# A change to a kernel

A Trainium2 kernel in Tile. Each change is traced through the code before it is run; then its result is given, and at the end why.

## The inputs

From the reference program:

~~~python
kernel_name = 'mk_recurrent_d1_jaxref_r2_1e5ea2'
~~~

The reference program's inputs, by name, type and shape:

~~~text
L0_attn_x: float32 [16, 1024, 512]
L0_attn_W_el: float32 [512, 24]
L0_attn_b_el: float32 [24]
L0_attn_W_le: float32 [24, 512]
L0_attn_b_le: float32 [512]
L0_ffn_router_w: float32 [8, 512]
L0_ffn_expert_weights: float32 [8, 512, 512]
~~~

## The kernel

This version passes the check below. Parts that the changes do not touch are left out, as marked.

~~~python
import math
from contextlib import ExitStack
import concourse.bass as bass
import concourse.tile as tile
from concourse import mybir
from concourse._compat import with_exitstack
F32 = mybir.dt.float32
BF16 = mybir.dt.bfloat16
U32 = mybir.dt.uint32
U16 = mybir.dt.uint16
I32 = mybir.dt.int32
AF = mybir.ActivationFunctionType
ALU = mybir.AluOpType
AX = mybir.AxisListType
ET = mybir.EngineType
P = 128
PSUM = bass.MemoryType.PSUM
DRAM = bass.MemoryType.DRAM
NPAIR = 28
W0, W1, BIAS, MEAN, SCALE, TOKEN, BITS, META = range(8)
ENTRY = META
IN_RANGE = "worked out on the chip from counts that add up to the number of tokens"
def pairs_of(ne=8):
    near = [(a, (a + d) % ne) for d in range(1, ne // 2) for a in range(ne)]
    return [tuple(sorted(k)) for k in near] + [(a, a + ne // 2) for a in range(ne // 2)]
# ... lines 26 to 39 left out
):
    nc = tc.nc
    E = x.shape[-1]
    H = E // 2
    NE = expert_w.shape[0]
    L = w_lat.shape[2] - NE
    KC = E // P
    TPT = 4
    BLK = TPT * P
    xf = x.rearrange("b s e -> (b s) e")
    of = out.rearrange("b s e -> (b s) e")
    N = xf.shape[0]
    NT = N // P
    NB = N // BLK
    EPS = 1e-5
    X = L + NE
    Q = E // 4
    XQ = X + Q
    WY = 2 * XQ
    C = X
    NREST = NPAIR - 1
    NPURE = NT - NREST
    NITEM = 2 * NREST + NE - 1
    SOON = 80
    PARTS_OF = (30, NPURE - 30)
    assert PARTS_OF[0] <= SOON - NREST
    const = ctx.enter_context(tc.tile_pool(name="const", bufs=1))
    bt = ctx.enter_context(tc.tile_pool(name="bt", bufs=1))
    dram = ctx.enter_context(tc.tile_pool(name="dram", bufs=1, space=DRAM))
    lists = dram.tile([NPAIR * N, ENTRY], I32, name="lists")
    yd = dram.tile([N, E], F32, name="yd")
    ed = dram.tile([NITEM * P, E], F32, name="ed")
    ident = const.tile([P, P], F32, name="ident")
    ident_b = const.tile([P, P], BF16, name="ident_b")
    wle3 = const.tile([96, E], BF16, name="wle3")
    w_sb = const.tile([P, NE, KC, E], F32, name="w_sb")
    small = ctx.enter_context(tc.tile_pool(name="small", bufs=3))
    mid = ctx.enter_context(tc.tile_pool(name="mid", bufs=1))
    p1c = ctx.enter_context(tc.tile_pool(name="p1c", bufs=1))
    ps_g = ctx.enter_context(tc.tile_pool(name="ps_g", bufs=2, space=PSUM))
    own = ctx.enter_context(tc.tile_pool(name="own", bufs=1))
    p1 = ExitStack()
    xin = p1.enter_context(tc.tile_pool(name="xin", bufs=5))
    front = p1.enter_context(tc.tile_pool(name="front", bufs=2))
    work = p1.enter_context(tc.tile_pool(name="work", bufs=2))
    sp = p1.enter_context(tc.tile_pool(name="sp", bufs=1))
    cs = sp.tile([P, X + Q], F32, name="cs")
    cd = sp.tile([P, X + Q], F32, name="cd")
    cm = sp.tile([P, 2, H + X], F32, name="cm")
    negb = p1c.tile([P, L], F32, name="negb")
    tri = p1c.tile([P, P], F32, name="tri")
    tri_b = p1c.tile([P, P], BF16, name="tri_b")
    ones_b = p1c.tile([P, P], BF16, name="ones_b")
    ones_f = p1c.tile([1, P], F32, name="ones_f")
    iota_e = p1c.tile([P, NE], F32, name="iota_e")
    cum = p1c.tile([P, NPAIR], BF16, name="cum")
    tok = p1c.tile([P, NT], I32, name="tok")
    eps = p1c.tile([P, 1], F32, name="eps")
    NR = 8 * NPAIR + NE
    ord_sb = p1c.tile([NPAIR, orders.shape[1]], F32, name="ord_sb")
    upto_o = ord_sb[:, 0:NPAIR]
    at = NPAIR
# ... lines 102 to 106 left out
    row_sb = p1c.tile([P, rows.shape[0]], F32, name="row_sb")
# ... lines 108 to 112 left out
    bit_i = p1c.tile([P, 32], I32, name="bit_i")
    ht_b = p1c.tile([TPT * L, TPT * 12], BF16, name="ht_b")
    def load_block(b: int):
        xt = xin.tile([P, TPT, E], F32, name="xt")
        nc.sync.dma_start(
            out=xt, in_=xf[b * BLK : (b + 1) * BLK, :].rearrange("(p j) e -> p j e", p=P)
        )
        return xt
    bas = w_sb[:, NE - 2, 0:2, :].rearrange("p a (b n) -> p (a b) n", b=2)
    gbas = w_sb[:, NE - 2, 2:4, :].rearrange("p a (b n) -> p (a b) n", b=2)
    wl = w_sb[0:96, NE - 3, 2, :]
    wh = w_sb[0:96, NE - 3, 3, :]
    lat = sp.tile([P, KC, X], F32, name="lat")
    ht = sp.tile([TPT * L, TPT * 12], F32, name="ht")
    scales = (2, 4, 8, 16, 32)
    lx = [math.log(sc) for sc in scales]
    NS, HW = len(scales), 2 * E // P
    head = sp.tile([P, HW], F32, name="head")
# ... lines 131 to 147 left out
    def constants():
        v, g = nc.vector, nc.gpsimd
        ki = sp.tile([P, KC + HW], I32, name="ki")
# ... lines 151 to 153 left out
        st.all = sp.tile([P, P], F32, name="all")
        st.own = sp.tile([P, P], F32, name="own")
# ... lines 156 to 159 left out
        kf = sp.tile([P, KC + HW], F32, name="kf")
        v.tensor_copy(kf, ki)
        st.wide = sp.tile([P, NS - 1, HW], F32, name="wide")
        st.part = sp.tile([P, NS - 1, HW], F32, name="part")
        for i, sc in enumerate(scales[:-1]):
            n = float(sc * sc)
            v.tensor_scalar(st.wide[:, i, :], kf[:, KC:], n, None, ALU.is_lt)
            v.tensor_scalar(st.part[:, i, :], st.wide[:, i, :], 1.0 / n, None, ALU.mult)
        n = float(NS)
        den = n * sum(x_ * x_ for x_ in lx) - sum(lx) ** 2
        st.slope = sp.tile([P, NS], F32, name="slope")
# ... lines 171 to 174 left out
    def arguments():
        v, kf = nc.vector, st.kf
        kr = sp.tile([P, KC], F32, name="kr")
        v.tensor_scalar(kr, kf, -1.0, float(E), ALU.mult, ALU.add)
        ka = sp.tile([P, KC], F32, name="ka")
        v.tensor_tensor(ka, kf, kr, ALU.min)
        v.tensor_scalar(ka, ka, 1.0 / E, 1e-8, ALU.mult, ALU.add)
        st.by1 = sp.tile([P, 2, KC], F32, name="by1")
        st.by0 = sp.tile([P, 2, KC], F32, name="by0")
# ... lines 184 to 188 left out
    def more_constants():
        v, g = nc.vector, nc.gpsimd
        g.iota(tok, pattern=[[BLK, NB], [1, TPT]], base=0, channel_multiplier=TPT)
        g.iota(ti, pattern=[[0, 1]], base=0, channel_multiplier=1)
        g.iota(qi, pattern=[[P, NITEM]], base=0, channel_multiplier=1)
        g.memset(ioff, 0)
        g.memset(ones_b, 1.0)
        g.memset(cum, 0.0)
        g.memset(ones_f, 1.0)
        for e in range(NE):
            g.memset(iota_e[:, e : e + 1], float(e))
    def setup():
        v = nc.vector
        cut = sp.tile([P, NS - 1, HW], F32, name="cut")
        sums = sp.tile([P, NS], F32, name="sums")
        every = head.unsqueeze(1)
        v.tensor_mul(cut, st.part, every.to_broadcast([P, NS - 1, HW]))
        v.tensor_reduce(sums[:, 0 : NS - 1], cut, AX.X, ALU.add)
        v.tensor_reduce(sums[:, NS - 1 :], head, AX.X, ALU.add)
# ... lines 208 to 213 left out
        above = sp.tile([P, NS, HW], F32, name="above")
# ... lines 215 to 219 left out
        cnt = sp.tile([P, NS], F32, name="cnt")
        v.tensor_reduce(cnt, above, AX.X, ALU.add)
        nc.tensor.matmul(pn, st.all, cnt, start=True, stop=True)
        ly = sp.tile([P, NS], F32, name="ly")
        v.tensor_scalar(ly, pn, 1.0, None, ALU.max)
        for py in pys:
            v.memset(py[:, 1, X + H : WY], 0.0)
        nc.scalar.activation(ly, ly, AF.Ln)
        nc.scalar.preload_act_table(AF.Sin)
        dim = sp.tile([P, 1], F32, name="dim")
        v.scalar_tensor_tensor(ly, ly, 1.0, st.slope, ALU.mult, ALU.mult, accum_out=dim)
        v.tensor_scalar(dim, dim, 1.0, 2.0, ALU.max, ALU.min)
        d2 = sp.tile([P, 1], F32, name="d2")
        v.tensor_scalar(d2, dim, 0.2, None, ALU.mult)
        arg = sp.tile([P, 2, KC], F32, name="arg")
        v.tensor_scalar(arg, st.by1, d2, dim, ALU.add, ALU.mult)
        v.tensor_add(arg, arg, st.by0)
        sn = sp.tile([P, 2, KC], F32, name="sn")
        nc.scalar.activation(sn, arg, AF.Sin)
        nc.scalar.preload_act_table_set("natural_log_exp_and_others")
        wp = sp.tile([P, 2, X], F32, name="wp")
        wt = sp.tile([P, KC, X], F32, name="wt")
# ... lines 242 to 244 left out
        gain = sp.tile([P, KC], F32, name="gain")
        v.tensor_mul(gain, sn[:, 0, :], sn[:, 1, :])
        for c in range(KC):
            n_ = Q if c < 2 else H
            v.tensor_scalar(
                gbas[:, c, 0:n_], bas[:, c, 0:n_], gain[:, c : c + 1], None, ALU.mult
# ... lines 251 to 268 left out
        spread(1)
        nc.scalar.copy(cs[:, X:], pys[0][:, 0, 0:Q])
        nc.scalar.copy(cd[:, X:], pys[0][:, 1, 0:Q])
        v.tensor_scalar(cs[:, L:X], wt[:, 0, L:], 0.25, None, ALU.mult)
        v.tensor_scalar(cd[:, L:X], wt[:, 1, L:], 0.25, None, ALU.mult)
        v.tensor_scalar(cm[:, :, H + L :], wt[:, 2:4, L:], 0.5, None, ALU.mult)
        spread(2)
        nc.scalar.copy(cm[:, :, 0:H], pys[1][:, :, 0:H])
        transpose(0)
        pw = ps_g.tile([P, 512], F32, name="pg")[:, 0 : KC * L].rearrange(
# ... lines 279 to 291 left out
        begin()
        nc.scalar.copy(cs[:, 0:L], pw[:, 0, :])
        nc.scalar.copy(cd[:, 0:L], pw[:, 1, :])
        nc.scalar.copy(cm[:, :, H : H + L], pw[:, 2:4, :])
        middle()
        transpose(1)
# ... lines 298 to 302 left out
    def setup_code():
        v = nc.vector
        term = sp.tile([96, E], BF16, name="term")
        def kept(k):
            r = slice(32 * k, 32 * k + 32)
            v.tensor_copy(
                by_turns(wle3[r, 0:H]), term[r, 0:H].rearrange("p (a q c) -> p a q c", a=2, c=C)
            )
            v.tensor_copy(wle3[r, H:E], term[r, H:E])
# ... lines 312 to 337 left out
    GT = 2 * TPT
    NG = NT // GT
    AHEAD_S, AHEAD_L = 11, 17
    PBUFS = AHEAD_S + 1
    RT = 2 * GT
    rounds = [(t, RT) for t in range(0, NT, RT)]
    xts = {}
    ps_t = p1.enter_context(tc.tile_pool(name="ps_t", bufs=2, space=PSUM))
    ps_y = p1.enter_context(tc.tile_pool(name="ps_y", bufs=2, space=PSUM))
    pys = [ps_y.tile([P, 2, 512], F32, name=f"py{i}", bufs=1) for i in range(2)]
    recs = [p1c.tile([P, 2 * GT, META], F32, name=f"rec{i}") for i in range(4)]
    rev = p1c.tile([P, NE], F32, name="rev")
    base_b = p1c.tile([1, NPAIR], BF16, name="base_b")
    ti = mid.tile([P, 1], I32, name="ti")
    tf = mid.tile([P, 1], F32, name="tf")
    qi = mid.tile([P, NITEM], I32, name="qi")
# ... lines 354 to 360 left out
    def total(g: int):
        k, j = groups[g // GT], g % GT
        if j == 0:
            k.sum = small.tile([P, GT], F32, name="sum")
            k.sq2 = small.tile([P, GT], F32, name="sq2")
        xr = xts[g // TPT][:, g % TPT, :]
        ps[g] = front.tile([P, H], F32, name="pp", bufs=PBUFS)
# ... lines 368 to 375 left out
    def level():
        while means:
            k, js = means.pop()
            nc.scalar.activation(k.rec[:, js, MEAN], k.sum[:, js], AF.Copy, scale=-4.0 / E)
    def spread(g: int):
        k, j = groups[g // GT], g % GT
        no = work.tile([P, E], BF16, name="no", bufs=2)
        nc.scalar.activation(
            no, xts[g // TPT][:, g % TPT, :], AF.Square, bias=k.sum[:, j : j + 1],
            scale=-float(E), accum_out=k.sq2[:, j : j + 1],
        )
    def scale(s: int, js=slice(0, 8)):
# ... lines 388 to 391 left out
        def made(name):
            return small.tile([P, GT], F32, name=name, bufs=2)[:, js]
        def a():
            o.ln = made("ln")
            nc.scalar.activation(o.ln, k.sq2[:, js], AF.Ln, bias=eps, scale=per)
            o.v = made("ln_v")
            nc.vector.tensor_scalar(o.v, k.sq2[:, js], -0.5 * per, -0.5 * EPS, ALU.mult, ALU.add)
        def b():
            nc.scalar.activation(o.ln, o.ln, AF.Exp, scale=-0.5)
            o.sq = made("ln_sq")
            nc.scalar.activation(o.sq, o.ln, AF.Square)
        def c():
            nc.vector.tensor_mul(o.v, o.sq, o.v)
            nc.vector.scalar_tensor_tensor(r, o.v, 1.5, o.ln, ALU.add, ALU.mult)
        return [a, b, c]
    def fold(g: int):
        k, j = groups[g // GT], g % GT
        xr = xts[g // TPT][:, g % TPT, :]
        p = ps.pop(g)
        sd = front.tile([P, H], F32, name="sd")
        nc.vector.scalar_tensor_tensor(
            sd[:, 0:Q], p[:, 0:Q], k.rec[:, j, MEAN : MEAN + 1], p[:, Q:H], ALU.add, ALU.add
        )
        nc.vector.tensor_sub(sd[:, Q:H], p[:, 0:Q], p[:, Q:H])
        m = front.tile([P, H], F32, name="mm")
        nc.vector.tensor_sub(m, xr[:, 0:H], xr[:, H:E])
        pms[g] = sd, m
    def transpose(g: int):
        pm = pms.pop(g)
        pt = ps_t.tile([P, KC, P], F32, name="pt")
        for c in range(KC):
            nc.tensor.transpose(pt[:, c, :], pm[c // 2][:, c % 2 * P : (c % 2 + 1) * P], ident)
        pmts[g] = front.tile([P, KC, P], F32, name="pmt", bufs=2)
        nc.scalar.copy(pmts[g], pt)
    def by_turns(a):
        return a.rearrange("p (q a c) -> p a q c", a=2, c=C)
    def y_room(g: int):
        b = g // TPT
        if g % TPT == 0:
            ybs[b] = work.tile([P, TPT, 2, WY], F32, name="yb", bufs=2)
        return ybs[b][:, g % TPT, :]
# ... lines 433 to 435 left out
        py = pys[g % 2]
# ... lines 437 to 451 left out
    def store(b: int):
        nc.sync.dma_start(
            out=yd[b * BLK : (b + 1) * BLK, :].rearrange("(p j) n -> p j n", p=P),
            in_=ybs[b].rearrange("p j h n -> p j (h n)")[:, :, 2 * X : 2 * X + E],
        )
    def take_ex(b: int, first: int = 0, past: int = TPT):
        s, a = b * TPT // GT, b * TPT % GT
        k = groups[s]
        if s % 2:
            k.ex = groups[s - 1].wide[:, GT:]
        elif a + first == 0:
            k.wide = small.tile([P, 2 * GT, X], F32, name="ex", bufs=2)
            k.ex = k.wide[:, 0:GT]
        to = k.ex[:, a + first : a + past]
        y = ybs[b][:, first:past]
        nc.vector.tensor_add(to, y[:, :, 0, 0:X], y[:, :, 0, X : 2 * X])
        nc.vector.tensor_add(to, to, y[:, :, 1, H : H + X])
    def code(s: int):
        k = groups[s]
        def bits():
            k.bits = small.tile([P, GT, L], BF16, name="bits", bufs=2)
            nc.vector.tensor_tensor(
                k.bits, k.ex[:, :, 0:L], negb.unsqueeze(1).to_broadcast([P, GT, L]), ALU.is_gt
            )
        def turn_bits(h):
            if h == 0:
                k.bt = small.tile([TPT * L, GT // TPT, P], BF16, name="bt", bufs=2)
            pg = ps_g.tile([P, 512], F32, name="pg")[0 : TPT * L, 0:P]
            nc.tensor.matmul(
                pg, k.bits[:, h : h + TPT, :].rearrange("p j l -> p (j l)"), ident_b, start=True, stop=True
            )
            nc.scalar.copy(k.bt[:, h // TPT, :], pg)
        def syndrome():
            pg = ps_g.tile([P, 512], F32, name="pg")[:, 0 : GT * 12]
            k.pg = pg.rearrange("p (j n) -> p j n", n=12)
            for h in range(GT // TPT):
                nc.tensor.matmul(
                    pg[:, h * TPT * 12 : (h + 1) * TPT * 12], k.bt[:, h, :], ht_b,
                    start=True, stop=True,
                )
        def correct():
            syn = small.tile([P, GT, 12], F32, name="syn")
            nc.vector.tensor_scalar(syn, k.pg, 0.5, None, ALU.is_gt)
            w = small.tile([P, GT], F32, name="w")
            nc.vector.tensor_reduce(w, syn, AX.X, ALU.add)
            fix = small.tile([P, GT, 12], BF16, name="fix")
# ... lines 498 to 503 left out
            worth = small.tile([P, GT, L], F32, name="worth", bufs=1)
# ... lines 505 to 518 left out
    def route(n: int):
        t0, S = rounds[n]
        SN = [P, S, NE]
        st = Group()
        def new(name, shape, dt=F32):
            full = [P, {S: 2 * GT}.get(shape[1], shape[1])] + list(shape[2:])
            made = small.tile(full, dt, name=name, bufs=4 if name == "dst" else 1)
            return made[:, 0 : shape[1]]
        def wide(a):
            return a.unsqueeze(2).to_broadcast(SN)
        rv = rev.unsqueeze(1).to_broadcast(SN)
        v = nc.vector
        def begin():
            s, j = t0 // GT, t0 % GT
            st.ex = groups[s].wide[:, j : j + S]
            st.rec = recs[(t0 // (2 * GT)) % 4][:, t0 % (2 * GT) : t0 % (2 * GT) + S, :]
            st.mx = st.m1 = new("mx", [P, S])
            v.tensor_reduce(st.mx, st.ex[:, :, L:X], AX.X, ALU.max)
            v.tensor_copy(st.rec.bitcast(I32)[:, :, TOKEN], tok[:, t0 : t0 + S])
        def shift():
            st.pb = new("pb", SN)
            v.tensor_tensor(st.pb, st.ex[:, :, L:X], wide(st.mx), ALU.subtract)
            nc.scalar.activation(st.pb, st.pb, AF.Exp)
        def total():
            st.sm = new("sm", [P, S])
            st.den = new("den", [P, S])
            st.ch = small.tile([P, 2, S], F32, name="ch", bufs=1)
            st.wt = small.tile([P, 2, S], F32, name="wt2", bufs=1)
            v.tensor_reduce(st.sm, st.pb, AX.X, ALU.add)
        def largest(src, hot):
            def b():
                st.eq = new("eq", SN)
                v.tensor_tensor(st.eq, src(), wide(st.mx), ALU.is_equal)
            def d():
                st.at = new("at" + hot, [P, S])
                setattr(st, "at" + hot, st.at)
                v.tensor_reduce(st.at, st.eq, AX.X, ALU.max)
            def e():
                setattr(st, hot, new(hot, SN))
                v.tensor_tensor(getattr(st, hot), rv, wide(st.at), ALU.is_equal)
            return [b, lambda: v.tensor_mul(st.eq, st.eq, rv), d, e]
        def rest():
            st.pr = new("pr", SN)
            v.scalar_tensor_tensor(
                st.pr, st.hot1, -1e30, st.ex[:, :, L:X], ALU.mult, ALU.add
            )
        def second():
            st.mx = new("m", [P, S])
            v.tensor_reduce(st.mx, st.pr, AX.X, ALU.max)
        ops = [begin, shift]
        ops += largest(lambda: st.ex[:, :, L:X], "hot1")
        ops += [rest, second] + largest(lambda: st.pr, "hot2")
        def chosen():
            st.sel = new("sel", [P, S, NE + NE // 2], BF16)
            v.tensor_add(st.sel[:, :, 0:NE], st.hot1, st.hot2)
            v.tensor_copy(st.sel[:, :, NE:], st.sel[:, :, 0 : NE // 2])
        def behind():
            st.p2 = new("p2", [P, S])
            v.tensor_tensor(st.p2, st.mx, st.m1, ALU.subtract)
            nc.scalar.activation(st.p2, st.p2, AF.Exp)
# ... lines 579 to 588 left out
        def pair(d, at):
            if d == 1:
                st.oh = new("oh", [P, S, NPAIR], BF16)
            n = min(NE, NPAIR - at)
            v.tensor_mul(
                st.oh[:, :, at : at + n], st.sel[:, :, 0:n], st.sel[:, :, d : d + n]
            )
        for d in range(1, NE // 2 + 1):
            ops.append(lambda d=d: pair(d, (d - 1) * NE))
        A = S // 4
        def quads():
            st.q4 = small.tile([P, 4, NPAIR], BF16, name="q4", bufs=1)[:, 0:A]
            o4 = st.oh.rearrange("p (a b) k -> p a b k", b=4)
            two = small.tile([P, 4, 2, NPAIR], BF16, name="q2", bufs=1)[:, 0:A]
            v.tensor_add(two, o4[:, :, 0:2, :], o4[:, :, 2:4, :])
            v.tensor_add(st.q4, two[:, :, 0, :], two[:, :, 1, :])
        def rank():
            pr = ps_g.tile([P, 512], F32, name="pg")[:, 0 : S * NPAIR]
# ... lines 607 to 635 left out
        def place():
            st.pl = new("pl", [P, S, NPAIR])
            v.tensor_mul(st.pl, st.pk, st.oh)
        def where():
            st.dst = new("dst", [P, S], I32)
            with nc.allow_low_precision("whole numbers"):
                v.tensor_reduce(st.dst, st.pl, AX.X, ALU.add)
        def scatter(j):
            assert groups[(t0 + j) // GT].packed
            dma = nc.gpsimd.indirect_dma_start(
                out=lists,
                out_offset=bass.IndirectOffsetOnAxis(ap=st.dst[:, j : j + 1], axis=0),
                in_=st.rec.bitcast(I32)[:, j, 0:ENTRY],
                in_offset=None,
                bounds_check=NPAIR * N - 1,
                oob_is_err=False,
            )
            tc.declare_no_dep(dma.ins, group="lists", reason="rows of their own")
            tc.add_to_no_dep_group("lists", dma.ins)
        def more():
            st.mo = small.tile([P, NPAIR], F32, name="mo", bufs=1)
            v.tensor_reduce(st.mo, st.q4.rearrange("p a k -> p k a"), AX.X, ALU.add)
        def weigh():
            v.tensor_mul(st.wt, st.ch, st.den.unsqueeze(1).to_broadcast([P, 2, S]))
        def biases():
            v.tensor_mul(st.ch, st.ch, st.wt)
        def swap():
            st.lo = new("lo", [P, S])
            v.tensor_tensor(st.lo, st.athot1, st.athot2, ALU.is_gt)
            v.tensor_sub(st.den, st.wt[:, 0, :], st.wt[:, 1, :])
# ... lines 666 to 679 left out
    def load_expert(e: int):
        nc.sync.dma_start(
            out=w_sb[:, e, :, :], in_=expert_w[e].rearrange("(c p) o -> p c o", p=P)
        )
    qf = bt.tile([P, NITEM], F32, name="qf")
    toks = [bt.tile([P, n], I32, name=f"toks{i}") for i, n in enumerate(PARTS_OF)]
    masks = [bt.tile([P, n], I32, name=f"masks{i}") for i, n in enumerate(PARTS_OF)]
    stats = [bt.tile([P, TOKEN, n], F32, name=f"stats{i}") for i, n in enumerate(PARTS_OF)]
    woff = [bt.tile([1, 2 * P], I32, name=f"woff{i}") for i in range(2)]
    qc = bt.tile([P, NITEM], F32, name="qc")
    ioff = bt.tile([1, 64], I32, name="ioff")
    row_r = bt.tile([P, NR], F32, name="row_r")
    adr_i = bt.tile([P, NITEM], I32, name="adr_i")
    adr_r = bt.tile([P, 3, NREST], I32, name="adr_r")
    md = Group()
    MAGIC = 12582912.0
    def floors(to, src, shift):
        nc.vector.tensor_scalar(to, src, shift, 1.0 / P, ALU.add, ALU.mult)
        nc.vector.tensor_scalar(to, to, MAGIC, -MAGIC, ALU.add, ALU.add)
    def whole_ops(part: int):
        k = Group()
        n = PARTS_OF[part]
        due = 0
        def lengths():
            nonlocal due
            due = thrown[0] + len(scatters)
            k.pc = ps_g.tile([P, 512], F32, name="pg")[0:NPAIR, 0:P]
            nc.tensor.matmul(k.pc, cum, ones_b, start=True, stop=True)
        def full():
            md.full = mid.tile([NPAIR, P], F32, name="full", bufs=2)
            floors(md.full, k.pc, 0.5 - P / 2)
            md.cnt = mid.tile([NPAIR, P], F32, name="cntk")
            nc.vector.tensor_copy(md.cnt, k.pc)
        def rows_():
            k.po = ps_g.tile([P, 512], F32, name="pg")[:, 0 : 2 * NPAIR]
            nc.tensor.matmul(k.po, md.full, whole_o[:, 0, :], start=True, stop=False)
            if part:
                nc.tensor.matmul(k.po, md.h, whole_o[:, 1, :], start=False, stop=False)
            nc.tensor.matmul(k.po, ones_f, whole_o[0:1, 2, :], start=False, stop=True)
        def where():
            start = mid.tile([P, 2 * NPAIR], F32, name="starts")
            nc.vector.tensor_copy(start, k.po)
            scr = mid.tile([P, NPAIR], F32, name="scr")
            k.at = mid.tile([P, 3], F32, name="at3")
            for i, st_ in enumerate((start[:, NPAIR:], steplo_r, stephi_r)):
                nc.vector.scalar_tensor_tensor(
                    scr, start[:, 0:NPAIR], tf, st_, ALU.is_le, ALU.mult,
                    accum_out=k.at[:, i : i + 1],
                )
            k.idx = mid.tile([P, 1], I32, name="idx")
            nc.vector.tensor_add(k.idx, k.at[:, 0:1], tf)
        def experts():
            k.pi = ps_g.tile([P, 512], F32, name="pg")[0:1, 0 : 2 * P]
            for h in range(2):
                nc.tensor.matmul(
                    k.pi[:, h * P : (h + 1) * P], k.at[:, 1 + h : 2 + h], ident,
                    start=True, stop=True,
                )
        def fetch():
            if thrown[0] < due:
                return False
            nc.vector.tensor_copy(woff[part], k.pi)
            k.tt = mid.tile([P, P, ENTRY], I32, name="tt")
            nc.gpsimd.indirect_dma_start(
# ... lines 744 to 750 left out
        def apart():
            k.tf = mid.tile([P, ENTRY, P], F32, name="ttf")
            nc.vector.tensor_copy(
                k.tf[0:n, 0:TOKEN, :],
                k.tt.bitcast(F32)[0:n, :, 0:TOKEN].rearrange("t c o -> t o c"),
            )
            nc.vector.tensor_copy(
                k.tf[0:n, TOKEN:, :], k.tt[0:n, :, TOKEN:].rearrange("t c o -> t o c")
            )
        def turned():
            k.pt = ps_g.tile([P, 512], F32, name="pg")[:, 0 : ENTRY * n].rearrange(
                "p (o t) -> p o t", o=ENTRY
            )
            for o in range(ENTRY):
                nc.tensor.transpose(k.pt[:, o, :], k.tf[0:n, o, :], ident[0:n, 0:n])
        def kept():
            nc.vector.tensor_copy(toks[part], k.pt[:, TOKEN, :])
            nc.vector.tensor_copy(masks[part], k.pt[:, BITS, :])
            nc.vector.tensor_copy(stats[part], k.pt[:, 0:TOKEN, :])
            nc.vector.tensor_scalar(
                stats[part][:, MEAN, :], stats[part][:, MEAN, :], -0.25, None, ALU.mult
            )
            ready.add(("whole", part))
        def upto():
            k.ph = ps_g.tile([P, 512], F32, name="pg")[0:NPAIR, 0:P]
            nc.tensor.matmul(k.ph, upto_o, md.full, start=True, stop=True)
        def bounded():
            if part == 0:
                md.h = mid.tile([NPAIR, P], F32, name="h")
                nc.vector.tensor_scalar(md.h, k.ph, float(n), None, ALU.min)
            else:
                more = mid.tile([NPAIR, P], F32, name="more")
                nc.vector.tensor_sub(more, k.ph, md.h)
                nc.vector.scalar_tensor_tensor(
                    md.h, more, float(n), md.h, ALU.min, ALU.add
                )
        aside.extend([None, lengths, None, full, None, rows_, None, where, upto, None, bounded])
        aside.extend([experts, None, fetch, None, None, apart, None, turned, None, kept])
    ready = set()
    def rest_b():
        pl = md.pl = ps_g.tile([P, 512], F32, name="pg")[0:NE, 0:P]
        nc.tensor.matmul(pl, len_o[:, 0:NE], md.cnt, start=True, stop=False)
        nc.tensor.matmul(pl, len_o[:, NE:], md.h, start=False, stop=True)
    def rest_c():
        md.c = mid.tile([NE, P], F32, name="c")
        floors(md.c, md.pl, P / 2 - 0.5)
    def rest_d():
        pr = md.pr = ps_g.tile([P, 512], F32, name="pg")[:, 0:NR]
        nc.tensor.matmul(pr, md.cnt, rows_o[:, 0, :], start=True, stop=False)
        nc.tensor.matmul(pr, md.h, rows_o[:, 1, :], start=False, stop=False)
        nc.tensor.matmul(pr, md.c, rows_o[0:NE, 2, :], start=False, stop=False)
        nc.tensor.matmul(pr, ones_f, rows_o[0:1, 3, :], start=False, stop=True)
    def rest_e():
        nc.vector.tensor_copy(row_r, md.pr)
    SEG = NE * (NE - 1)
# ... lines 806 to 809 left out
    GI = 8
    def item_ends(room):
        starts = first_i.rearrange("p (e k) -> p e k", e=NE)[:, :, 0]
        end = mid.tile([P, NE], F32, name="end")
# ... lines 814 to 822 left out
        nc.vector.tensor_mul(cmp, cmp, end.unsqueeze(1).to_broadcast([P, NITEM, NE]))
        nc.vector.tensor_reduce(qc, cmp, AX.X, ALU.max)
        nc.vector.scalar_tensor_tensor(qc, qc, -1.0, qf, ALU.add, ALU.min)
    def item_adr(j: int, room):
        n = min(GI, NITEM - j)
        cmp = room[:, 0 : n * SEG].rearrange("p (g k) -> p g k", k=SEG)
        jump = room[:, GI * SEG : GI * SEG + n]
# ... lines 830 to 839 left out
    def item_experts(room):
        cmp = room[0:1, 0 : NITEM * (NE - 1)].rearrange("p (g k) -> p g k", k=NE - 1)
        starts = first_i.rearrange("p (e k) -> p e k", e=NE)[0:1, 1:, 0]
        nc.vector.tensor_tensor(
            cmp,
            qf[0:1, :].unsqueeze(2).to_broadcast([1, NITEM, NE - 1]),
            starts.unsqueeze(1).to_broadcast([1, NITEM, NE - 1]),
            ALU.is_ge,
        )
        with nc.allow_low_precision("whole numbers"):
            nc.vector.tensor_reduce(ioff[:, 0:NITEM], cmp, AX.X, ALU.add)
        ready.add("experts")
    def rest_adr(i: int, room, first, past):
        n = past - first
        cmp = room[:, 0 : n * NPAIR].rearrange("p (g k) -> p g k", k=NPAIR)
        jump = room[:, GI * SEG : GI * SEG + n]
        q = qf[:, first:past]
        nc.vector.tensor_tensor(
            cmp,
            q.unsqueeze(2).to_broadcast([P, n, NPAIR]),
            first_r.unsqueeze(1).to_broadcast([P, n, NPAIR]),
            ALU.is_ge,
        )
        step = row_r[:, (1 + i) * NPAIR : (2 + i) * NPAIR]
        nc.vector.tensor_mul(cmp, cmp, step.unsqueeze(1).to_broadcast([P, n, NPAIR]))
        nc.vector.tensor_reduce(jump, cmp, AX.X, ALU.add)
        nc.vector.tensor_add(adr_r[:, i, first:past], jump, q)
        ready.add(("rest", i, first > 0))
    routes, now, aside, thrown = [], [], [], [0]
    lead = Group()
    def lead_x():
        assert ("whole", 0) in ready
        lead.x = own.tile([P, E], F32, name="x0")
        gather(lead.x, xf, toks[0][:, 0:1], N)
    def lead_normal():
        lead.xn = work.tile([P, E], F32, name="xn0", bufs=1)
        nc.vector.tensor_scalar(
            lead.xn, lead.x, stats[0][:, MEAN, 0:1], stats[0][:, SCALE, 0:1], ALU.subtract, ALU.mult
        )
    def lead_turn():
        pt = ps_t.tile([P, KC, P], F32, name="pt")
        for c in range(KC):
            nc.tensor.transpose(pt[:, c, :], lead.xn[:, c * P : (c + 1) * P], ident)
        lead.xt = own.tile([P, KC, P], F32, name="xt0")
        nc.scalar.copy(lead.xt, pt)
    def gather(dst, src, idx, limit):
        nc.gpsimd.indirect_dma_start(
            out=dst,
            out_offset=None,
            in_=src,
            in_offset=bass.IndirectOffsetOnAxis(ap=idx, axis=0),
            bounds_check=limit - 1,
            oob_is_err=False,
        )
    def push(queue, n=99):
        for _ in range(n):
            if not queue or queue[0] is None:
                break
            if queue[0]() is False:
                return
            queue.pop(0)
        if queue and queue[0] is None:
            queue.pop(0)
    def throw(n):
        for _ in range(min(n, len(scatters))):
            scatters.pop(0)()
            thrown[0] += 1
    def pass_1():
        scales = []
        def steps(ops, n):
            for _ in range(min(n, len(ops))):
                ops.pop(0)()
        nc.scalar.preload_act_table_set("natural_log_exp_and_others")
        loads()
        constants()
        more_constants()
        setup()
        rest = setup_code()
        totals, spreads = list(range(6, NT)), list(range(6, NT))
        for g in range(-2, NT):
            if (g + AHEAD_L) % TPT == 0 and 4 <= (g + AHEAD_L) // TPT < NB:
                xts[(g + AHEAD_L) // TPT] = load_block((g + AHEAD_L) // TPT)
            if g >= 4 and g % TPT == 2 and g // TPT <= NE:
                load_expert(g // TPT - 1)
            if g % TPT == 1 and g > 1:
                take_ex(g // TPT - 1)
            if g < 0:
                continue
            if g + 2 < NT:
                fold(g + 2)
            level()
            steps(scales, 1)
            while totals and totals[0] <= g + AHEAD_S + 1 and totals[0] <= 2 * g + GT:
                total(totals.pop(0))
            while spreads and spreads[0] <= g + AHEAD_S and spreads[0] <= 2 * g + GT - 1:
                spread(spreads[0])
                s, j = divmod(spreads.pop(0), GT)
                if j == GT - 1:
                    scales += scale(s, slice(TPT, GT)) if s == 0 else scale(s)
            if 1 < g + 1 < NT:
                transpose(g + 1)
            steps(rest, 2)
            if g == NT - 1:
                lead_turn()
            filt(g)
            if g % GT == 1 and g > 1:
                now.extend(code(g // GT - 1))
            for n, (t, size) in enumerate(rounds):
                if g == t + size + 1:
                    routes.extend(route(n))
                    if t + size == SOON:
                        routes.append(lambda: whole_ops(0))
            if g < NT - TPT:
                throw(1)
            if now:
                now.pop(0)()
            push(routes, 4)
            push(aside)
            if g == NT - 12:
                lead_x()
            if g == NT - 4:
                lead_normal()
        assert not scales
        take_ex(NB - 1)
    with tc.manual_schedule():
        pass_1()
    p1.close()
    AHEAD_K, AHEAD_X, AHEAD_P, AHEAD_Y, AHEAD_N, AHEAD_T = 10, 7, 4, 5, 5, 3
    BEHIND = 3
    xgp = ctx.enter_context(tc.tile_pool(name="xgp", bufs=14))
    w1 = ctx.enter_context(tc.tile_pool(name="w1", bufs=4))
    w2 = ctx.enter_context(tc.tile_pool(name="w2", bufs=3))
    ps_x = ctx.enter_context(tc.tile_pool(name="ps_x", bufs=1, space=PSUM))
    ps_e = ctx.enter_context(tc.tile_pool(name="ps_e", bufs=4, space=PSUM))
    ps_c = ctx.enter_context(tc.tile_pool(name="ps_c", bufs=1, space=PSUM))
    room = w2.tile([P, 512], F32, name="part0", bufs=2)
    pcs = ps_c.tile([96, 4, P], F32, name="pc")
    class Tile:
        def __init__(self, kind: str, n: int):
            self.kind, self.n = kind, n
    def fetch_tok(k):
        if k.kind == "whole":
            part = int(k.n >= PARTS_OF[0])
            assert ("whole", part) in ready
            t = k.n - part * PARTS_OF[0]
            k.tok = toks[part][:, t : t + 1]
            k.bits = masks[part][:, t : t + 1]
            k.w0, k.w1, k.bias, k.mean, k.scale = (
                stats[part][:, i, t : t + 1] for i in range(TOKEN)
            )
            return
        if k.kind == "item":
            entry = w2.tile([P, ENTRY], I32, name="entry", bufs=16)
            assert ("item", k.n // GI * GI) in ready
            adr = adr_i[:, k.n : k.n + 1]
        else:
            assert ("rest", 0, k.n >= half) in ready
            entry = w2.tile([P, ENTRY], I32, name="rentry", bufs=NREST)
            adr = adr_r[:, 0, k.n : k.n + 1]
        gather(entry, lists, adr, NPAIR * N)
        k.tok, k.bits = (entry[:, i : i + 1] for i in (TOKEN, BITS))
        k.w0, k.w1, k.bias, k.low, k.scale = (
            entry.bitcast(F32)[:, i : i + 1] for i in range(TOKEN)
        )
    def fetch_x(k):
        if k is tiles[0]:
            k.x = lead.x
            return
        k.x = xgp.tile([P, E], F32, name="xg")
        gather(k.x, xf, k.tok, N)
    def fetch_y(k):
        if k.kind == "item":
            return
        k.row = w2.tile([P, E], F32, name="yg", bufs=8)
        gather(k.row, yd, k.tok, N)
    def fetch_parts(k):
        if k.kind == "rest":
            k.parts = []
            for h in range(2):
                assert "stored" in ready and ("rest", 1 + h, k.n >= half) in ready
                part = w2.tile([P, E], F32, name=f"part{h}", bufs=2)
                gather(part, ed, adr_r[:, 1 + h, k.n : k.n + 1], NITEM * P)
                k.parts.append(part)
    def normalize(k):
        if k.kind == "rest" or k is tiles[0]:
            return
        k.xn = w1.tile([P, E], F32, name="xn2", bufs=3)
        if k.kind == "item":
            k.mean = w2.tile([P, 1], F32, name="mean1", bufs=2)
            nc.vector.tensor_scalar(k.mean, k.low, -0.25, None, ALU.mult)
        nc.vector.tensor_scalar(k.xn, k.x, k.mean, k.scale, ALU.subtract, ALU.mult)
    def turn(k):
        if k is tiles[0]:
            k.xt = lead.xt
        if k.kind == "rest" or k is tiles[0]:
            return
        pt = ps_x.tile([P, KC * P], F32, name="pt2")
        for c in range(KC):
            nc.tensor.transpose(pt[:, c * P : (c + 1) * P], k.xn[:, c * P : (c + 1) * P], ident)
        k.xt = w1.tile([P, KC, P], F32, name="xt2", bufs=3)
        nc.scalar.copy(k.xt.rearrange("p c t -> p (c t)"), pt)
    def halves(k):
        k.pl = w1.tile([P, 2 * E], U16, name="pl", bufs=2)
        nc.scalar.copy(
            k.pl.rearrange("p (h e) -> p h e", h=2),
            k.xn.bitcast(U16).rearrange("p (e h) -> p h e", h=2),
        )
        k.plt = w1.tile([P, 2 * KC, P], U16, name="plt", bufs=3)
        nc.sync.dma_start_transpose(out=k.plt, in_=k.pl)
    def joined(k):
        k.xt = w1.tile([P, KC, P], F32, name="xt2", bufs=3)
        nc.scalar.copy(
            k.xt.bitcast(U16).rearrange("p c (t h) -> p h c t", h=2),
            k.plt.rearrange("p (h c) t -> p h c t", h=2),
        )
    regs = {}
    def load_regs(src, i: int):
        _, vals = nc.values_load_multi_w_load_instructions(
            src[0:1, i : i + 4],
            engines=(ET.PE,),
            min_val=0,
            max_val=NE - 1,
            skip_runtime_bounds_check_because=IN_RANGE,
        )
        for n in range(4):
            regs[id(src), i + n] = vals[n]
    def expert(k, h: int):
        if k.kind == "whole":
            part = int(k.n >= PARTS_OF[0])
            src, i = woff[part], h * P + k.n - part * PARTS_OF[0]
        else:
            assert "experts" in ready
            src, i = ioff, k.n
        if (id(src), i) not in regs:
            load_regs(src, i)
        return regs.pop((id(src), i))
    def product(k, h: int):
        pe = ps_e.tile([P, E], F32, name="pe")
        e = expert(k, h)
        for c in range(KC):
            nc.tensor.matmul(
                pe.unsqueeze(1),
                k.xt[:, c, :],
                w_sb[:, bass.ds(e, 1), c, :],
                start=(c == 0),
                stop=(c == KC - 1),
            )
        return pe
    def triple(k):
        if k.kind == "item":
            return
        k.b3 = w2.tile([P, 3, 32], BF16, name="b3", bufs=3)
        some = w2.tile([P, 32], I32, name="some", bufs=2)
        nc.vector.tensor_tensor(some, k.bits.to_broadcast([P, 32]), bit_i, ALU.bitwise_and)
        nc.vector.tensor_tensor(
            k.b3,
            some.unsqueeze(1).to_broadcast([P, 3, 32]),
            bit_i.unsqueeze(1).to_broadcast([P, 3, 32]),
            ALU.is_equal,
        )
    def turn_code(k):
        if k.kind == "item":
            return
        pc = pcs[:, k.at % 4, :]
        nc.tensor.matmul(
            pc, k.b3.rearrange("p k l -> p (k l)"), ident_b, start=True, stop=True
        )
        k.ct = w2.tile([96, P], BF16, name="ct", bufs=4)
        nc.scalar.copy(k.ct, pc)
    def mend(k):
        if k.kind == "item":
            return
        pool, name = (ps_e, "pe") if routes or aside else (ps_g, "pg")
        pw = k.pw = pool.tile([P, E], F32, name=name)
        nc.tensor.matmul(pw, k.ct, wle3, start=True, stop=True)
    def spread_out(k):
        if k.kind == "item":
            return
        nc.vector.tensor_add(k.row, k.pw, k.row)
        k.mix = w2.tile([P, E], F32, name="mix", bufs=3)
        sd, m = by_turns(k.row[:, 0:H]), k.row[:, H:E]
        mix = k.mix[:, 0:H].rearrange("p (a q c) -> p a q c", a=2, c=C)
        nc.vector.tensor_add(mix[:, 0], sd[:, 0], sd[:, 1])
        nc.vector.tensor_sub(mix[:, 1], sd[:, 0], sd[:, 1])
        nc.vector.tensor_sub(k.mix[:, H:E], k.mix[:, 0:H], m)
        nc.vector.tensor_add(k.mix[:, 0:H], k.mix[:, 0:H], m)
    def scaled(out, src, k):
        nc.scalar.activation(out, src, AF.Copy, scale=k.w0)
    def parts_of(k):
        return (slice(0, H), slice(H, E)) if k is tiles[-1] else (slice(0, E),)
    def added(k, src):
        for c in parts_of(k):
            nc.vector.scalar_tensor_tensor(
                k.acc[:, c], src[:, c], k.w1, k.acc[:, c], ALU.mult, ALU.add
            )
            nc.scalar.activation(k.acc[:, c], k.acc[:, c], AF.Silu, bias=k.bias)
    def work_on(k, beside):
        if k.kind == "item":
            pe = product(k, 0)
            beside()
            res = w2.tile([P, E], F32, name="res", bufs=2)
            nc.scalar.copy(res, pe)
            nc.sync.dma_start(out=ed[k.n * P : (k.n + 1) * P, :], in_=res)
            if k.n == NITEM - 1:
                ready.add("stored")
            return
        k.acc = w1.tile([P, E], F32, name="acc", bufs=3)
        if k.kind == "whole":
            pe = product(k, 0)
            scaled(k.acc, pe, k)
            beside()
            added(k, product(k, 1))
        else:
            beside()
            scaled(k.acc, k.parts[0], k)
            added(k, k.parts[1])
    def combine(k):
        if k.kind == "item":
            return
        for c in parts_of(k):
            nc.vector.tensor_mul(k.mix[:, c], k.mix[:, c], k.acc[:, c])
            nc.vector.tensor_add(k.x[:, c], k.mix[:, c], k.x[:, c])
    def put(k):
        if k.kind == "item":
            return
        dma = nc.gpsimd.indirect_dma_start(
            out=of,
            out_offset=bass.IndirectOffsetOnAxis(ap=k.tok, axis=0),
            in_=k.x,
            in_offset=None,
            bounds_check=N - 1,
            oob_is_err=False,
        )
        tc.declare_no_dep(dma.ins, group="rows", reason="rows of their own")
        tc.add_to_no_dep_group("rows", dma.ins)
    LEAD, PAUSE, AMONG = 28, 5, 0
    TAIL = NPURE - LEAD - PAUSE - AMONG
    kinds = ["whole"] * LEAD
    def mixed(kind, n, among):
        for j in range(n):
            yield kind
            yield from ["whole"] * ((j + 1) * among // n - j * among // n)
    kinds += mixed("item", NITEM, AMONG)
    kinds += ["whole"] * PAUSE
    kinds += mixed("rest", NREST, TAIL)
    seen = {}
    tiles = []
    for kind in kinds:
        tiles.append(Tile(kind, seen.get(kind, 0)))
        tiles[-1].at = len(tiles)
        seen[kind] = tiles[-1].n + 1
    assert seen == {"whole": NPURE, "item": NITEM, "rest": NREST}
    half = NREST // 2
    now += code(NG - 1)
    routes += route(len(rounds) - 1) + [lambda: whole_ops(1)] + [None] * 6
    for op in (rest_b, rest_c, rest_d, rest_e):
        routes += [op, None]
    for op in (
        [lambda: item_ends(room), lambda: item_adr(0, room), lambda: item_experts(room)]
        + [lambda j=j: item_adr(j, room) for j in range(GI, NITEM, GI)]
        + [
            lambda i=i, a=a, b=b: rest_adr(i, room, a, b)
            for i in range(3)
            for a, b in ((0, half), (half, NREST))
        ]
    ):
        routes += [op, None]
    NTILE = len(tiles)
    def each(n, op):
        if 0 <= n < NTILE:
            op(tiles[n])
    late = [1 + k // 2 for k in range(NTILE)]
    crossed = [k >= 6 and t.kind != "rest" for k, t in enumerate(tiles)]
    rests = [t for t in tiles if t.kind == "rest"]
    early = {LEAD + NITEM * j // NREST: t for j, t in enumerate(rests)}
    due = {
        "turn": [
            None if crossed[k] else max(k - AHEAD_T, min(k - 2, 3)) for k in range(NTILE)
        ],
        "halves": [k - 4 if crossed[k] else None for k in range(NTILE)],
        "joined": [k - 2 if crossed[k] else None for k in range(NTILE)],
        "triple": [max(k - 3, late[k]) for k in range(NTILE)],
        "turn_code": [max(k - 2, late[k]) for k in range(NTILE)],
        "mend": [max(k - 1, late[k]) for k in range(NTILE)],
    }
    due["spread_out"] = [max(k, m + 1) for k, m in enumerate(due["mend"])]
    due["combine"] = [max(k + 1, m) for k, m in enumerate(due["spread_out"])]
    def those(n, name, op):
        k = range(max(0, n - 2), min(NTILE, n + 5))
        for i in k:
            if due[name][i] == n:
                op(tiles[i])
    with tc.manual_schedule():
        gone = 0
        for n in range(-AHEAD_K, NTILE + 2):
            if n in early:
                fetch_tok(early[n])
            each(n + AHEAD_K, lambda k: k.kind != "rest" and fetch_tok(k))
            each(n + AHEAD_X, fetch_x)
            each(n + AHEAD_P, fetch_parts)
            if n == 0:
                for i in range(AHEAD_Y):
                    each(i, fetch_y)
            if n >= 0:
                each(n + AHEAD_Y, fetch_y)
            each(n + AHEAD_N, normalize)
            those(n, "triple", triple)
            those(n, "spread_out", spread_out)
            those(n, "combine", combine)
            while gone < min(n - BEHIND if n < NTILE - 1 else n, NTILE):
                put(tiles[gone])
                gone += 1
            def beside():
                those(n, "turn", turn)
                those(n, "turn_code", turn_code)
                those(n, "mend", mend)
                those(n, "joined", joined)
                those(n, "halves", halves)
            if 0 <= n < NTILE:
                work_on(tiles[n], beside)
            else:
                beside()
            if n >= 0:
                throw(3)
                if now:
                    now.pop(0)()
                push(routes, 10)
                push(aside)
def kernel(
    L0_attn_x,
    L0_attn_W_el,
    L0_attn_b_el,
    L0_attn_W_le,
    L0_attn_b_le,
    L0_ffn_router_w,
    L0_ffn_expert_weights,
):
    import numpy as np
    import concourse.bacc as bacc
    from concourse.bass_utils import run_bass_kernel_spmd
    E = L0_attn_x.shape[-1]
    N = L0_attn_x.shape[0] * L0_attn_x.shape[1]
    NE = L0_ffn_expert_weights.shape[0]
    k = np.arange(E)
    turn = 2.0 * np.pi * ((k[:, None] * k[None, :]) % E) / E
    basis = ((np.cos(turn) + np.sin(turn)) / np.sqrt(E)).astype(np.float32)
    basis = np.concatenate([basis[k::n, : E // 2] for k, n in ((0, 4), (2, 4), (1, 2))])
    words = (
        "111011100011 110111000110 101110001101 011100011011 000011111111 111100000000 "
        "000011110000 110011001100 101010101010 010101010101 100110011001 011001100110"
    ).split()
    golay_t = np.zeros((24, 12), np.float32)
    golay_t[:12] = [[float(v) for v in r] for r in words]
    golay_t[12:] = np.eye(12)
    golay_4 = np.zeros((96, 48), np.float32)
    for j in range(4):
        golay_4[24 * j : 24 * j + 24, 12 * j : 12 * j + 12] = golay_t
    square = np.stack([np.eye(P), np.triu(np.ones((P, P)), 1)], axis=1).astype(np.float32)
    w_lat = np.concatenate([np.asarray(L0_attn_W_el), np.asarray(L0_ffn_router_w).T], axis=1)
    w_lat = w_lat.reshape(E // P, P, -1).transpose(1, 0, 2)
    w_le3 = np.zeros((3, 32, E), np.float32)
    w_le3[:, :24] = np.asarray(L0_attn_W_le)
    w_le3[:, 24] = np.asarray(L0_attn_b_le)
    pairs = pairs_of(NE)
    dims = 2 * NPAIR + NE + 1
    unit = np.eye(dims)
    n_, h_, c_, one = unit[:NPAIR], unit[NPAIR : 2 * NPAIR], unit[2 * NPAIR : -1], unit[-1]
    whole = [h_[k] - (h_[k - 1] if k else 0.0) for k in range(NPAIR)]
    left = [n_[k] - P * whole[k] for k in range(NPAIR)]
    row_at = [k * float(N) * one + P * whole[k] for k in range(NPAIR)]
    first = [sum(left[:k], 0.0 * one) for k in range(NPAIR)]
    segs = [
        [pairs.index(tuple(sorted((e, (e + i) % NE)))) for i in range(1, NE)] for e in range(NE)
    ]
    starts = [
        P * sum(c_[:e], 0.0 * one) + sum([left[k] for k in segs[e][:i]], 0.0 * one)
        for e in range(NE)
        for i in range(NE - 1)
    ]
    flat = [k for s in segs for k in s]
    def of_pair(k, e):
        return starts[e * (NE - 1) + segs[e].index(k)]
    def steps(a):
        return [a[i] - (a[i - 1] if i else 0.0) for i in range(len(a))]
    cols = list(first)
    cols += steps([row_at[k] - first[k] for k in range(NPAIR)])
    cols += steps([of_pair(k, pairs[k][0]) - first[k] for k in range(NPAIR)])
    cols += steps([of_pair(k, pairs[k][1]) - first[k] for k in range(NPAIR)])
    cols += starts
    cols += steps([row_at[k] - s for k, s in zip(flat, starts)])
    cols += [sum(left[k] for k in segs[e]) for e in range(NE)]
    cols = np.stack(cols, axis=1)
    lens = np.stack([sum(left[k] for k in segs[e]) for e in range(NE)], axis=1)
    upto = np.triu(np.ones((NPAIR, NPAIR)))
    tall = np.zeros((4, NPAIR, cols.shape[1]))
    tall[0], tall[1] = cols[:NPAIR], cols[NPAIR : 2 * NPAIR]
    tall[2, :NE], tall[3, 0] = cols[2 * NPAIR : -1], cols[-1]
    w_starts = [sum(n_[:k], 0.0 * one) - (h_[k - 1] if k else 0.0) for k in range(NPAIR)]
    w_rows = [k * float(N // P) * one + whole[k] - w_starts[k] for k in range(NPAIR)]
    w_cols = np.stack(w_starts + steps(w_rows), axis=1)
    w_tall = np.zeros((3, NPAIR, 2 * NPAIR))
    w_tall[0], w_tall[1] = w_cols[:NPAIR], w_cols[NPAIR : 2 * NPAIR]
    w_tall[2, 0] = w_cols[-1]
    orders = np.concatenate(
        [upto, *w_tall, lens[:NPAIR], lens[NPAIR : 2 * NPAIR], *tall], axis=1
# ... lines 1345 to 1347 left out
    rows = np.concatenate(
        [
            base,
            *(ends[1:] - ends[:-1]).T,
            np.asarray(L0_attn_b_el),
            [2.0**i if i < len(golay_t) else 0.0 for i in range(32)],
        ]
    )
# ... lines 1356 to 1368 left out
    args = [
        nc.dram_tensor(n, a.shape, mybir.dt.from_np(a.dtype), kind="ExternalInput").ap()
        for n, a in arrays.items()
    ]
    out = nc.dram_tensor("out", L0_attn_x.shape, F32, kind="ExternalOutput").ap()
# ... lines 1374 to 1378 left out
~~~

## The check

Each version is built for the chip and then run in the instruction-level simulator with its race detector on. The run must end, and the outputs must be finite and agree with the reference within bounds. A version can fail by a data race, a semaphore race, a deadlock, NaN or inf, wrong values, a read of memory that it has not written, or a refusal by the build. The simulator fills memory that was never written with NaN and refuses most reads of bytes that still belong to an earlier tile. Tile gives a tile its slot at its first write; tiles of one tag take their slots in the order in which the code first writes them, while other ready work may be reordered; a deadlock over slots is found when the kernel is built. The race detector takes semaphore waits and drains, with what follows from them, as order. Queue order serves between TensorE's matmuls and transposes, except in the row-tile case below; on another engine it does not order a compute instruction's write after an earlier compute instruction's read, whatever the distance. It also counts as data races, when nothing orders them, two engines on one PSUM bank and 32-partition quadrant, reads included; two matmuls from different row tiles of one tiling mode into one bank and quadrant; and two Pool instructions in which different Q7 cores both read or both write the same 16 partitions, the cores being counted from each operand's start partition. A wait on an engine's compute instruction covers its earlier compute instructions. Most reads of SBUF or PSUM bytes last written under another tensor's name are refused, padding included.

## Change 1, to the kernel above

~~~diff
--- before.py
+++ after.py
@@ -964,7 +964,7 @@
     with tc.manual_schedule():
         pass_1()
     p1.close()
-    AHEAD_K, AHEAD_X, AHEAD_P, AHEAD_Y, AHEAD_N, AHEAD_T = 10, 7, 4, 5, 5, 3
+    AHEAD_K, AHEAD_X, AHEAD_P, AHEAD_Y, AHEAD_N, AHEAD_T = 11, 8, 4, 5, 6, 3
     BEHIND = 3
     xgp = ctx.enter_context(tc.tile_pool(name="xgp", bufs=14))
     w1 = ctx.enter_context(tc.tile_pool(name="w1", bufs=4))
@@ -1036,7 +1036,7 @@
         pt = ps_x.tile([P, KC * P], F32, name="pt2")
         for c in range(KC):
             nc.tensor.transpose(pt[:, c * P : (c + 1) * P], k.xn[:, c * P : (c + 1) * P], ident)
-        k.xt = w1.tile([P, KC, P], F32, name="xt2", bufs=3)
+        k.xt = w1.tile([P, KC, P], F32, name="xt2", bufs=4)
         nc.scalar.copy(k.xt.rearrange("p c t -> p (c t)"), pt)
     def halves(k):
         k.pl = w1.tile([P, 2 * E], U16, name="pl", bufs=2)
@@ -1047,7 +1047,7 @@
         k.plt = w1.tile([P, 2 * KC, P], U16, name="plt", bufs=3)
         nc.sync.dma_start_transpose(out=k.plt, in_=k.pl)
     def joined(k):
-        k.xt = w1.tile([P, KC, P], F32, name="xt2", bufs=3)
+        k.xt = w1.tile([P, KC, P], F32, name="xt2", bufs=4)
         nc.scalar.copy(
             k.xt.bitcast(U16).rearrange("p c (t h) -> p h c t", h=2),
             k.plt.rearrange("p (h c) t -> p h c t", h=2),
@@ -1137,8 +1137,8 @@
         if k.kind == "item":
             pe = product(k, 0)
             beside()
-            res = w2.tile([P, E], F32, name="res", bufs=2)
-            nc.scalar.copy(res, pe)
+            res = w2.tile([P, E], F32, name=f"part{k.n % 2}", bufs=2)
+            nc.vector.tensor_copy(res, pe)
             nc.sync.dma_start(out=ed[k.n * P : (k.n + 1) * P, :], in_=res)
             if k.n == NITEM - 1:
                 ready.add("stored")
@@ -1216,16 +1216,16 @@
         "turn": [
             None if crossed[k] else max(k - AHEAD_T, min(k - 2, 3)) for k in range(NTILE)
         ],
-        "halves": [k - 4 if crossed[k] else None for k in range(NTILE)],
-        "joined": [k - 2 if crossed[k] else None for k in range(NTILE)],
-        "triple": [max(k - 3, late[k]) for k in range(NTILE)],
-        "turn_code": [max(k - 2, late[k]) for k in range(NTILE)],
+        "halves": [k - 5 if crossed[k] else None for k in range(NTILE)],
+        "joined": [k - 3 if crossed[k] else None for k in range(NTILE)],
+        "triple": [max(k - 4, late[k] - 1) for k in range(NTILE)],
+        "turn_code": [max(k - 3, late[k] - 1) for k in range(NTILE)],
         "mend": [max(k - 1, late[k]) for k in range(NTILE)],
     }
     due["spread_out"] = [max(k, m + 1) for k, m in enumerate(due["mend"])]
     due["combine"] = [max(k + 1, m) for k, m in enumerate(due["spread_out"])]
     def those(n, name, op):
-        k = range(max(0, n - 2), min(NTILE, n + 5))
+        k = range(max(0, n - 2), min(NTILE, n + 6))
         for i in k:
             if due[name][i] == n:
                 op(tiles[i])
~~~

### Trace

1. The diff, in order.
   - AHEAD_K 10→11, AHEAD_X 7→8, AHEAD_N 5→6: token fetch, x gather and `normalize` each move one trip earlier (tags `entry`, `xg`, `xn2`).
   - `xt2` goes from 3 to 4 slots in `turn` and in `joined`.
   - An item's `res` takes tag `part0` or `part1` (2 slots each, `part0` shared with `room`), and its copy moves from ScalarE to VectorE.
   - `halves` and `joined` move to k-5 and k-3. `triple` and `turn_code` move to max(k-4, late-1) and max(k-3, late-1). `those` scans up to n+5.

2. Operands and space. `nc.vector.tensor_copy(res, pe)` reads fp32 PSUM and writes fp32 SBUF, and the Trainium skill's PSUM page lets VectorE read PSUM. One `pe` is one bank (512 fp32). `xt2` gains 2 KiB per partition, while the old `res` tag gave up 4 KiB. Space shrinks.

3. `xg`, 14 slots. Tile n+8 is gathered at trip n, before that trip's puts. Puts emitted by the end of trip n-1 cover tiles up to n-5. Live tiles are n-4..n+8, which is 13. That fits.

4. `xt2`, 4 slots. In a whole tile's `work_on`, `joined(n+3)` is emitted between `product(n,0)` and `product(n,1)`, so n, n+1, n+2 and n+3 are live: four tiles, four slots. `plt` holds at most three tiles because `joined(n+3)` precedes `halves(n+5)`. `ct` lives from k-3 to k-1 and fits in 4.

5. The `room`/`part0` sharing. `room` is written by `item_ends` and last used by the last `rest_adr`. With L the trip that runs `whole_ops(1)`, one group is pushed per trip: five further Nones, `rest_b` at L+6, `item_ends` at L+10, `item_adr(0)` at L+11, the last `rest_adr` at L+25. Item 0 writes `part0` at trip 28 and item 2 at trip 30. The second slot serves item 0 while `room` lives. Item 2 can use whichever of `room` and item 0 has been released, and item 0 is released by its own store. L depends on the length of `route`, which is partly left out.

6. The assert `("item", 0) in ready` is now met at trip 28-11 = 17, so `item_adr(0)` must run by trip 16, which means L ≤ 5. The left-out part of `route` decides this, so no finding is taken from it.

7. `xn2` still has three slots: `k.xn = w1.tile([P, E], F32, name="xn2", bufs=3)`. In steady state `normalize(n+6)` comes before `halves(n+5)`, and `halves(n+4)` came a trip earlier. Two tiles are live there, so the steady state fits.

8. The first trips need a separate run, because tiles 1 to 5 use `turn` rather than `halves`. `turn` is due at max(k-3, min(k-2,3)): tile 1 at -1, tile 2 at 0, tile 3 at 1, tile 4 at 2, tile 5 at 3. These dates did not move. `normalize` is at k-6: tile 1 at -5, 2 at -4, 3 at -3, 4 at -2, 5 at -1, 6 at 0. Tile 0 is skipped, its input being `lead.xt`.

9. Slots: tiles 1, 2 and 3 take all three. `normalize(4)` waits for `turn(1)`, `normalize(5)` for `turn(2)`, and `normalize(6)` for the next release, `turn(3)`. Is a wait on a later line already fatal? Before the change, `normalize(4)` at trip -1 also stood ahead of `turn(1)` in that trip's `beside()`. The two are on different engines (VectorE, TensorE), so such a wait is fatal only if TensorE's work up to that `turn` needs VectorE work queued behind the waiting `normalize`.

10. `normalize(4)`: TensorE reaches `turn(1)` at trip -1 with nothing from VectorE beyond `normalize(1)`. `normalize(5)`: `turn(2)` at trip 0 stands after `product(0,0)`, which reads `lead.xt`, and before `turn_code`. Both waits can be met.

11. `normalize(6)` at trip 0. VectorE's order there is `each(n + AHEAD_N, normalize)` and then `those(n, "triple", triple)`. With late = 1, 1, 2, 2, ..., `triple` is due at max(-4, 0) = 0 for tile 0 and max(-3, 0) = 0 for tile 1. So `triple(0)` and `triple(1)`, both `nc.vector.tensor_tensor`, stand behind `normalize(6)`.

12. TensorE's order at trip 0: `product(0,0)`, `turn(2)`, `turn_code(0)`, `turn_code(1)` (due max(-3,0) = 0 and max(-2,0) = 0), `product(0,1)`. At trip 1 come `product(1,0)` and `turn(3)`. `turn_code(0)` is `nc.tensor.matmul(pc, k.b3...)` and reads the `b3` that `triple(0)` writes.

13. The cycle: `normalize(6)` waits for an `xn2` slot, which needs `turn(3)`. `turn(3)` is behind `turn_code(0)` on TensorE. `turn_code(0)` waits for `triple(0)`, and `triple(0)` is behind `normalize(6)` on VectorE. The Trainium skill's TensorE page says matmuls start and complete in program order, only weight loads being pulled ahead, and that VectorE's queue is strict FIFO. Neither engine can step round the wait.

14. Could another slot free up sooner? The holders at that point are tiles 3, 4 and 5, with turns at trips 1, 2 and 3, all later than `turn_code(0)`. Nor can another order be chosen where both streams follow the code: the loop is inside `with tc.manual_schedule():`.

15. The old numbers, as a check on the count: `normalize(6)` was at trip 1, and `triple(0)` and `turn_code(0)` were both at max(.., late) = 1. At trip 1 `beside` calls `turn` before `turn_code`, so `turn(3)` came ahead of `turn_code(0)` on TensorE. Trip 0's products need only `lead.xt`, weights and PSUM slots, so the old order had no cycle. Moving the code steps to trip 0 put `turn_code(0)` ahead of `turn(3)`, and moving `normalize(6)` to trip 0 kept it ahead of `triple(0)`. This cycle, the one with `normalize(6)` and `turn(3)`, arises from the two moves together.

16. Weighing. The `xn2` cycle stands on printed lines and holds wherever manual order is kept. The early-fetch assert and the `room` sharing depend on left-out lines and are only possible faults. The forecast is a deadlock over `xn2` slots among `normalize(6)`, `triple(0)`, `turn_code(0)` and `turn(3)`, most likely found when the kernel is built.

Verdict before the run: it deadlocks (chance of passing: 7 in 100).

### Result

The version deadlocked.

~~~text
DeadlockException: Deadlock detected!
Tile xn2_4719 (needed by I-4720, InstTensorScalarPtr from kernel.py::1030) is waiting for a slot of tag 'xn2' (without tag= or offset=, a tile's tag is its name) of pool 'w1' (bufs=3); all of that tag's slots are held by xn2_4670, xn2_4676, xn2_4682.
Tile yg_5000 (needed by I-5003, InstDMACopy from kernel.py::886) is waiting for a slot of tag 'yg' (without tag= or offset=, a tile's tag is its name) of pool 'w2' (bufs=8); all of that tag's slots are held by yg_4695, yg_4699, yg_4703, yg_4707, yg_4711, yg_4715, yg_4809, yg_4894.
If the tiles on a line above must be live at the same time, raise bufs= for their tag or give some of them another tag.
  line 1374, in kernel: with tile.TileContext(nc) as tc:
~~~

## Trying a fix

Step 13 found it: the tag 'xn2' (bufs=3) is full, the three held tiles being xn2 of tiles 3, 4 and 5, and xn2_4719 is tile 6's. The yg_5000 line follows from the same stall. A fourth slot makes `normalize(6)` wait for `turn(2)`, ahead of `turn_code(0)`.

~~~diff
--- before.py
+++ after.py
@@ -1024,5 +1024,5 @@
         if k.kind == "rest" or k is tiles[0]:
             return
-        k.xn = w1.tile([P, E], F32, name="xn2", bufs=3)
+        k.xn = w1.tile([P, E], F32, name="xn2", bufs=4)
         if k.kind == "item":
             k.mean = w2.tile([P, 1], F32, name="mean1", bufs=2)
~~~

With four slots, `normalize(6)` needs `turn(2)`, `normalize(7)` needs `turn(3)`, and both stand on TensorE before any code step that their trip's `triple` feeds. Later trips fit as before. The slot adds 2 KiB; with `xt2` it uses the 4 KiB that `res` gave up, so the total equals the passing kernel's. The build reached scheduling, so the early-fetch assert likely held. The sharing of `room` with `part0` remains the main risk. Chance of passing: 85 in 100.

The patched version passed the check.

The run confirms that one more `xn2` slot cures the fault in this check; the patched version was not run on a chip. No line of the change is taken back and no order is added. It gives up 2 KiB per partition. Another place, by the printed lines and not run, is AHEAD_N back at 5, which would put `normalize(6)` at trip 1 again and give up the earlier normalizing.

## Why change 1 failed

The rule that decides is that a wait for a slot can be met only by work that is not itself queued behind the waiting instruction, through any chain of in-order engines. It comes from the printed order under `with tc.manual_schedule():` and, for the engine order, from the skill page that step 13 names. Before the change, tile 6 was normalized at trip 1, where `beside` puts `turn(3)` before the code steps of that trip.

On a chip. The build stops while the instructions are being ordered, so no program exists and nothing reaches a chip.

The trace in hindsight. The forecast was right, and by the true cause: steps 11 to 13 decided it, step 14 naming the same three holders.

One side remark is false. Step 15 says trip 0's products "need only `lead.xt`, weights and PSUM slots"; `product` also calls `expert`, which loads registers from `woff[0]`. That does not open a cycle, as `woff[0]` is written by `fetch` in the first pass.

Steps 5 and 6 rested on left-out lines. The deadlock is reported from `with tile.TileContext(nc) as tc:`, so the early-fetch assert likely held. The patched version keeps both the early fetch and the `part0` sharing, and the check found no fault in either.

To carry over. When a manually ordered pipeline moves a producer earlier, or moves other work ahead of the consumers that free its slots, recount its tag's slots in the first trips, where the consumers have other dates. Then check that the consumer freeing the slot is not queued behind work that needs something after the waiting producer.
